# A change to a kernel

A Trainium2 kernel in raw Bass. Each change is traced through the code before it is run; then its result is given, and at the end why.

## The inputs

From the reference program:

~~~python
kernel_name = 'mk_decoder_preln_d1_seqx_r2_07b9dd'
~~~

The reference program's inputs, by name, type and shape:

~~~text
x: float32 [2, 2048, 512]
ctx_1024: float32 [2, 154, 512]
L0_attn_w_qkv: float32 [512, 1536]
L0_attn_proj_matrix: float32 [16, 32, 128]
L0_attn_w_out: float32 [512, 512]
L0_attn_b_out: float32 [512]
L0_xattn_Wq: float32 [512, 512]
L0_xattn_bq: float32 [512]
L0_xattn_Wk: float32 [512, 512]
L0_xattn_bk: float32 [512]
L0_xattn_Wv: float32 [512, 512]
L0_xattn_bv: float32 [512]
L0_xattn_Wo: float32 [512, 512]
L0_xattn_bo: float32 [512]
L0_ffn_router_w: float32 [512, 8]
L0_ffn_w_gate: float32 [8, 512, 256]
L0_ffn_w_up: float32 [8, 512, 256]
L0_ffn_w_down: float32 [8, 256, 512]
L0_ffn_ws_gate: float32 [512, 512]
L0_ffn_ws_up: float32 [512, 512]
L0_ffn_ws_down: float32 [512, 512]
~~~

## The kernel

This version passes the check below. Parts that the changes do not touch are left out, as marked.

~~~python
import itertools
from contextlib import ExitStack
import concourse.bass as bass
import numpy as np
from concourse import mybir
F32 = mybir.dt.float32
F32R = mybir.dt.float32r
BF16 = mybir.dt.bfloat16
ALU = mybir.AluOpType
ACT = mybir.ActivationFunctionType
AX = mybir.AxisListType
P = 128
HI, LO = 0, 1
PASSES = ((HI, HI), (HI, LO), (LO, HI))
D = 512
C = D // P
H = 16
HD = D // H
HG = P // HD
G = H // HG
F = 128
TB = 512
TT = TB // P
KEYS = 154
KREM = KEYS - P
KPAD = 32
E = 8
# ... lines 28 to 31 left out
UNIT = 2 * C * FE + FT * D
# ... lines 33 to 46 left out
def x3_slot(stage, n):
    first = UNIT + n % X3_SLOTS * X3_PART
# ... lines 49 to 55 left out
        self.jobs, self.banks, self.n = jobs, banks, len(jobs)
        self.n_act = sum(a for _, a, _ in jobs)
# ... lines 58 to 66 left out
def constants():
    ident = np.eye(P, dtype=np.float32)
    quad = np.arange(P) // HD
    key = np.arange(P) % HD
    mask = (quad[:, None] == np.arange(HG)).astype(np.float32)
    mask_keys = mask * (key < KREM)[:, None]
    one_col = np.zeros((P, G, HD), np.float32)
    rem_ones = np.zeros((P, G, P), np.float32)
    spread = np.zeros((P, G, P), np.float32)
    for g in range(G):
        one_col[:, g, g] = 1
        for p in range(P):
# ... lines 79 to 96 stand in the diff
    BLK = a["x"].shape[1] // TB
    NBLK = NB * BLK
# ... lines 99 to 101 left out
    q_dram = nc.dram_tensor("q_scratch", [NBLK, 2, HD, H * TB], F32).ap()
    x1_dram = nc.dram_tensor("x1_scratch", [NBLK, P, TT * D], F32).ap()
    xq_dram = nc.dram_tensor("xq_scratch", [NBLK, 2, P, C * TB], F32).ap()
    x3_dram = nc.dram_tensor("x3_scratch", [NBLK, P, C * TB], F32).ap()
    with ExitStack() as whole:
# ... lines 107 to 109 left out
        with ExitStack() as linear:
            kv_w = linear.enter_context(nc.sbuf_tensor("kv_w", [P, NB, H, HD], F32))
            ks_w = linear.enter_context(nc.sbuf_tensor("ks_w", [P, NB, H, HD], F32))
# ... lines 113 to 124 left out
def project(nc, a, NBLK, BLK, x_blk, q_dram, ident, f_w, k3, q_in, kv_w, ks_w, half, stage):
    NB = NBLK // BLK
    STEPS = G * TT
    LAST = NBLK - 1
# ... lines 129 to 133 left out
    def body_jobs(i):
        m, jobs = i + 1, []
# ... lines 136 to 149 left out
    def plan(i):
        units = [(key, n) for key in body_jobs(i) for n in range(length(key))]
        steps = []
        for g in range(G):
            part = units[len(units) * g // G:len(units) * (g + 1) // G]
            pieces = []
            for key, group in itertools.groupby(part, lambda unit: unit[0]):
                ns = [n for _, n in group]
# ... lines 158 to 163 left out
    JOBS = [(0, "T", t) for t in range(TT)]
# ... lines 165 to 168 left out
    ACT_AT, DVE_AT, n_act, n_dve = {}, {}, 0, 0
    for key in JOBS:
        n_act += key[1] in ("T", "Q", "K", "V")
        n_dve += key[1] != "V"
        ACT_AT[key], DVE_AT[key] = n_act, n_dve
    with ExitStack() as ctx:
        def sb(name, shape, dt=F32):
            return ctx.enter_context(nc.sbuf_tensor("pr_" + name, shape, dt))
        def sem(name):
            return ctx.enter_context(nc.semaphore("pr_" + name))
# ... lines 179 to 196 left out
        f_in, next_in, const_in, const_set = sem("f_in"), sem("next_in"), sem("const_in"), sem("const_set")
# ... lines 198 to 210 left out
        with nc.Block() as block:
            @block.sync
            def _(sp):
                def load_x(m):
                    if m:
                        sp.wait_ge(filled, POS[(m - 1, "T", TT - 1)] + 1)
                    sp.dma_start(x[:], x_blk[m]).then_inc(x_in, 16)
# ... lines 218 to 355 left out
                def norm(m, t):
                    dve.wait_ge(rstd_set, m + 1)
                    nc.vector.tensor_scalar(x[:, t], x[:, t], mv[:, t, 0:1], rstd[:, t:t + 1],
                                            ALU.subtract, ALU.mult).then_inc(xn_set, 1)
# ... lines 360 to 530 left out
def attend_linear(nc, a, NBLK, BLK, x_blk, q_dram, x1_dram, xq_dram, ident, f_w, q3, q_in, kv_w, ks_w, half, stage):
    SLOTS, PER, QSLOTS, HBANKS, BANKS = 8, 2, 8, 3, 3
# ... lines 533 to 546 left out
    JOBS = []
# ... lines 548 to 554 left out
    with ExitStack() as ctx:
        def sb(name, shape, dt=F32):
            return ctx.enter_context(nc.sbuf_tensor("li_" + name, shape, dt))
        def sem(name):
            return ctx.enter_context(nc.semaphore("li_" + name))
        wo = sb("wo", [P, 2, C, D], F32R)
        wq = sb("wq", [P, 2, C, D], F32R)
        spread = sb("spread", [P, G, P], F32R)
# ... lines 563 to 579 left out
        bank = [ctx.enter_context(nc.psum_tensor(f"li_bank{n}", [P, 512], F32)) for n in range(BANKS)]
        p_num = ctx.enter_context(nc.psum_tensor("li_p_num", [P, 512], F32))
        p_den = ctx.enter_context(nc.psum_tensor("li_p_den", [P, 512], F32))
        const_in, next_in, spread_set = sem("const_in"), sem("next_in"), sem("spread_set")
# ... lines 584 to 595 left out
        xb_set, stats_set, aggr_set = sem("xb_set"), sem("stats_set"), sem("aggr_set")
# ... lines 597 to 607 left out
        with nc.Block() as block:
            @block.sync
            def _(sp):
                def load_q(b, g):
                    sp.wait_ge(h_full, H * (b - 1) + HG * (g + 1))
                    load_group(sp, q_dram, b, g, q3, q_in[g])
# ... lines 614 to 678 left out
                def take_num(b, g):
                    act.wait_ge(num_full, G * b + g + 1)
                    if b:
                        act.wait_ge(norm_lo, G * (b - 1) + g + 1)
                    nc.scalar.copy(num[:, g], p_num[:]).then_inc(num_taken, 1)
# ... lines 684 to 691 left out
                def reciprocal_high(i, n):
                    cols = slice(n * TB // 2, (n + 1) * TB // 2)
                    act.wait_ge(recip_set, 2 * i + n + 1)
                    nc.scalar.copy(rec[:, HI, cols], den[:, 1, cols]).then_inc(rec_hi, 1)
                def normalised(i, g):
                    if g == 0:
                        act.wait_ge(o_full, TT * i) if i else None
                    act.wait_ge(r_taken, G * i + g + 1)
                    nc.scalar.copy(u_att[:, HI, g], num[:, g]).then_inc(norm_hi, 1)
                def turned(i, t):
                    if t == 0 and i:
                        act.wait_ge(xq_full, G * i)
                    act.wait_ge(t_full, TT * i + t + 1)
                    nc.scalar.copy(u_ln[:, HI, :, t * P:(t + 1) * P],
                                   bank_of(i, "T", t)[:].rearrange("p (c n) -> p c n", c=C)).then_inc(turn_hi, 1)
# ... lines 707 to 770 left out
            def _(dve):
# ... lines 772 to 775 left out
                def normalise(i, g):
                    dve.wait_ge(num_taken, G * i + g + 1)
                    dve.wait_ge(r_full, G * i + g + 1)
                    nc.vector.tensor_tensor(num[:, g], num[:, g], bank_of(i, "R", g)[:], ALU.mult).then_inc(r_taken, 1)
                def add_out(i, t):
# ... lines 781 to 783 left out
                    nc.vector.tensor_tensor(x[:, t], x[:, t], bank_of(i, "O", t)[:], ALU.add).then_inc(o_taken, 1)
# ... lines 785 to 791 left out
                def norm(i, t):
                    n = TT * i + t
                    dve.wait_ge(rstd_set, n + 1)
                    if n >= 2:
                        dve.wait_ge(t_full, n - 1)
                    nc.vector.tensor_scalar(xn[:, t % 2], x[:, t], mv[:, t, 0:1], rstd[:, t:t + 1],
                                            ALU.subtract, ALU.mult).then_inc(xn_set, 1)
                def turned(i, t):
                    part = slice(t * P, (t + 1) * P)
                    dve.wait_ge(turn_hi, TT * i + t + 1)
                    nc.vector.tensor_tensor(u_ln[:, LO, :, part], bank_of(i, "T", t)[:].rearrange("p (c n) -> p c n", c=C),
                                            u_ln[:, HI, :, part].bitcast(F32), ALU.subtract).then_inc(turn_lo, 1)
# ... lines 804 to 816 left out
                def query(m, g):
                    dve.wait_ge(xq_hi, G * m + g + 1)
                    nc.vector.scalar_tensor_tensor(xq[:, g % 2, LO], bank_of(m, "XQ", g)[:], bq[:, g:g + 1],
                                                   xq[:, g % 2, HI].bitcast(F32), ALU.add, ALU.subtract)\
                        .then_inc(xq_taken, 1)
                def slot(i, s, ahead, now, behind):
                    first, second = [(lambda h=h: head(i + 1, h)) if ahead else (lambda: None)
                                     for h in range(PER * s, PER * (s + 1))]
                    if i == -1 and s == SLOTS - 1:
                        dve.wait_ge(const_in, 48)
                        nc.vector.tensor_copy(spread[:], spread_raw).then_inc(spread_set, 1)
                    if s == 1 and now:
                        reciprocal(i, 1)
                    if s == 6 and now:
# ... lines 831 to 855 stand in the diff
                        dve.wait_ge(wo_hi, 1)
# ... lines 857 to 870 left out
            def _(pe):
                def bank_free(key):
                    n = POS[key] - BANKS
                    if n >= 0:
                        m, kind, index = JOBS[n]
# ... lines 876 to 883 left out
                def attend_group(b, g):
                    n = G * b + g
                    pe.wait_ge(qp_set, H * b + HG * (g + 1))
                    slot_of = lambda j: qp[:, (HG * n + j) % QSLOTS]
# ... lines 888 to 899 left out
                def spread_out(i, g):
# ... lines 901 to 904 left out
                        mm = nc.tensor.matmul(bank_of(i, "R", g)[:], spread[:, g], rec[:, s], start=(s == HI),
                                              stop=(s == LO))
# ... lines 907 to 916 left out
                        mm = nc.tensor.matmul(bank_of(i, "O", t)[:], u_att[:, s, g, t * P:(t + 1) * P], wo[:, m, g],
                                              start=(n == 0), stop=(n == MM - 1))
                    if hi == MM:
                        mm.then_inc(o_full, 1)
                def transposes(i, t):
                    bank_free((i, "T", t))
                    pe.wait_ge(xn_set, TT * i + t + 1)
                    for c in range(C):
                        mm = nc.tensor.transpose(bank_of(i, "T", t)[:, c * P:(c + 1) * P], xn[:, t % 2, c * P:(c + 1) * P],
                                                 ident[:])
                    mm.then_inc(t_full, 1)
# ... lines 928 to 940 left out
                def slot(i, s, ahead, now, behind):
                    for h in range(PER * s, PER * (s + 1) if ahead else 0):
                        head(i + 1, h)
                    for job in PLAN[s]:
# ... lines 945 to 947 left out
                        {"XQ": queries, "ND": attend_group, "R": spread_out, "O": out_proj, "T": transposes}[job[0]](
                            m, *job[1:])
                turns(slot)
def attend_cross(nc, a, NB, BLK, x1_dram, xq_dram, x2_dram, x3_dram, ident, half, stage):
    SU = HG + 1
    SLOTS = 2 * SU
    NBLK = NB * BLK
# ... lines 955 to 988 stand in the diff
    POS = {key: n for n, key in enumerate(JOBS)}
    BANKS, SBANKS = 3, 2
    ON_ACT = [n for n, key in enumerate(JOBS) if key[1] in ("T", "MT")]
    DVE_AT, ACT_AT, n_act = {}, {}, 0
    for n, key in enumerate(JOBS):
        n_act += n in ON_ACT
        DVE_AT[key], ACT_AT[key] = n + 1 - n_act, n_act
    with ExitStack() as ctx:
        def sb(name, shape, dt=F32):
            return ctx.enter_context(nc.sbuf_tensor("cr_" + name, shape, dt))
# ... lines 999 to 1006 stand in the diff
        rem_ones = sb("rem_ones", [P, G, P])
        spread = sb("spread", [P, G, P], F32R)
# ... lines 1009 to 1012 left out
        q3 = sb("q3", [ROWS, QRING, HG, TB], F32R)
        u = sb("u", [P, 2, C, TB], F32R)
        xn = sb("xn", [P, 2, D])
        ring = sb("ring", [P, SLOTS, TB])
# ... lines 1017 to 1025 left out
        mxt = sb("mxt", [H, TB], F32R)
        CTXW = P + KPAD + P
        ctx_t = sb("ctx_t", [P, C, CTXW])
        bv = sb("bv", [P, D])
        bank = [ctx.enter_context(nc.psum_tensor(f"cr_bank{n}", [P, 512], F32)) for n in range(BANKS)]
        s_bank = [ctx.enter_context(nc.psum_tensor(f"cr_s_bank{n}", [P, 512], F32)) for n in range(SBANKS)]
# ... lines 1032 to 1039 stand in the diff
        filled, dve_read, act_read, s_full, s_read = (sem("filled"), sem("dve_read"), sem("act_read"), sem("s_full"),
                                                      sem("s_read"))
        heads_used, num_full, num_taken = sem("heads_used"), sem("num_full"), sem("num_taken")
        den_full, den_set, rec_set, recip_set = sem("den_full"), sem("den_set"), sem("rec_set"), sem("recip_set")
        rec_hi = sem("rec_hi")
        norm_hi, norm_lo, mx_in = sem("norm_hi"), sem("norm_lo"), sem("mx_in")
# ... lines 1046 to 1059 stand in the diff
            return (G * i + g) % QRING
        with nc.Block() as block:
            @block.sync
            def _(sp):
                def load_context(b):
                    sp.dma_start(ctx_t[:], a["ctxT"][b].rearrange("(c p) n -> p c n", p=P)).then_inc(ctx_in, 16)
                def load_q(i, g):
                    n = G * i + g
                    if n >= QRING:
                        sp.wait_ge(s_full, SU * (n - QRING + 1))
                    src = xq_dram[i].rearrange("s (j d) (g t) -> s d g j t", j=HG, g=G)
                    for r, s in enumerate((HI, LO, HI)):
# ... lines 1072 to 1089 stand in the diff
                    sp.wait_ge(act_read, ACT_AT[(i, "T", TT - 1)])
                    sp.dma_start(x3_dram[i], x3[:].rearrange("p g t -> p (g t)")).then_inc(x3_out, 16)
                def load_x(i):
                    if i:
                        sp.wait_ge(x2_out, 16 * i)
                        sp.wait_ge(xn_set, TT * i)
                    sp.dma_start(x[:].rearrange("p t d -> p (t d)"), x1_dram[i]).then_inc(x_in, 16)
                load_context(0)
# ... lines 1098 to 1123 stand in the diff
                        sp.dma_start(stage[:, 0:UNIT], a["units"][0]).then_inc(next_in, 16)
                        sp.wait_ge(v_set, 2 * NB)
# ... lines 1126 to 1134 stand in the diff
                sp.wait_ge(next_in, 16 * (1 + X3_SLOTS))
                sp.wait_ge(x2_out, 16 * NBLK)
                sp.wait_ge(x3_out, 16 * NBLK)
# ... lines 1138 to 1148 stand in the diff
                    cols = slice(n * TB // 2, (n + 1) * TB // 2)
# ... lines 1150 to 1152 left out
                def add_bias(i, t):
                    if t == 0:
                        pool.wait_ge(x_in, 16 * (i + 1))
                    nc.gpsimd.tensor_tensor(x[:, t], x[:, t], bias[:], ALU.add).then_inc(xb_set, 1)
                pool.wait_ge(spread_set, 1)
# ... lines 1158 to 1173 left out
            def _(act):
                def context(b, groups=range(G)):
# ... lines 1176 to 1181 left out
                def weights(i, g, lo=0, hi=SU):
# ... lines 1183 to 1188 left out
                    for j in range(lo, hi):
                        act.wait_ge(s_full, SU * n + j + 1)
                        nc.scalar.activation(ring[:, SU * (n % 2) + j], s_bank[(SU * n + j) % SBANKS][:], ACT.Exp,
                                             scale=float(HD) ** -0.5).then_inc(s_read, 1)
                def take_num(i, g):
                    act.wait_ge(num_full, G * i + g + 1)
                    if i:
                        act.wait_ge(norm_lo, G * (i - 1) + g + 1)
                    nc.scalar.copy(num[:, g], p_num[g % 2][:]).then_inc(num_taken, 1)
                def reciprocal_high(i, n):
                    cols = slice(n * TB // 2, (n + 1) * TB // 2)
                    act.wait_ge(recip_set, 2 * i + n + 1)
                    nc.scalar.copy(rec[:, HI, cols], den[:, 1, cols]).then_inc(rec_hi, 1)
                def normalised(i, groups=range(G)):
# ... lines 1203 to 1210 stand in the diff
                        nc.scalar.copy(x3[:, :, t * P:(t + 1) * P],
                                       bank_of(i, "T", t)[:].rearrange("p (c n) -> p c n", c=C)).then_inc(act_read, 1)
                def maxima_out(i):
                    act.wait_ge(filled, POS[(i, "MT")] + 1)
                    if i:
                        act.wait_ge(mx_in, 16 * G * i)
                    nc.scalar.copy(mxt[:], bank_of(i, "MT")[0:H, :]).then_inc(act_read, 1)
                    act.wait_ge(act_read, ACT_AT[(i, "MT")])
# ... lines 1219 to 1224 left out
                for i in range(NBLK):
                    if i == 0:
                        context(0)
# ... lines 1228 to 1259 stand in the diff
                        normalised(i - 1, (2, 3))
                        weights(i, 2, 4, SU)
# ... lines 1262 to 1272 stand in the diff
                normalised(NBLK - 1)
# ... lines 1274 to 1281 stand in the diff
                            .then_inc(dve_read, 1)
                def context_values(b):
                    dve.wait_ge(filled, POS[(b, "CV", 0)] + 1)
                    nc.vector.tensor_tensor(v_w[:, b], bank_of(b, "CV", 0)[:], bv[:], ALU.add).then_inc(dve_read, 1)
                    dve.wait_ge(filled, POS[(b, "CV", 1)] + 1)
                    nc.vector.tensor_tensor(v_tmp, bank_of(b, "CV", 1)[:], bv[:], ALU.add).then_inc(dve_read, 1)
                    dve.wait_ge(dve_read, DVE_AT[(b, "CV", 1)])
                    nc.vector.tensor_tensor(v_rem[:, b, 0:2], v_tmp[:, 0:D // 2].rearrange("p (g j d) -> p g j d", g=2, j=HG),
                                            mask_keys(), ALU.mult).then_inc(v_set, 1)
                    nc.vector.tensor_tensor(v_rem[:, b, 2:4], v_tmp[:, D // 2:D].rearrange("p (g j d) -> p g j d", g=2, j=HG),
                                            mask_keys(), ALU.mult).then_inc(v_set, 1)
                def mask_keys():
                    return small[:, HG:2 * HG].rearrange("p (g j d) -> p g j d", g=1, d=1).broadcast_to([P, 2, HG, HD])
                def maximum(i, g, n):
# ... lines 1296 to 1302 left out
                    src = bank_of(i, "MX", g, n)[:, 0:len(pieces) * KEYS].rearrange("p (n k) -> p n k", k=KEYS)
# ... lines 1304 to 1307 left out
                def maxima(units):
                    for i, _, g, n in units:
                        maximum(i, g, n)
                def divide(i):
# ... lines 1312 to 1314 left out
                    for n in range(2):
                        cols = slice(n * TB // 2, (n + 1) * TB // 2)
                        nc.vector.reciprocal(den[:, 1, cols], den[:, 0, cols]).then_inc(recip_set, 1)
                def normalise(i):
                    for g in range(G):
                        dve.wait_ge(num_taken, G * i + g + 1)
                        dve.wait_ge(filled, POS[(i, "R", g)] + 1)
# ... lines 1322 to 1331 stand in the diff
                    nc.vector.tensor_copy(pause[:], half[:, 0:1])
# ... lines 1333 to 1335 left out
                def norm(i, t):
                    dve.wait_ge(rstd_set, TT * i + t + 1)
                    if t >= 2:
                        dve.wait_ge(filled, POS[(i, "T", t - 2)] + 1)
                    nc.vector.tensor_scalar(xn[:, t % 2], x[:, t], mv[:, t, 0:1], rstd[:, t:t + 1],
                                            ALU.subtract, ALU.mult).then_inc(xn_set, 1)
                dve.wait_ge(w_hi, 1)
                nc.vector.tensor_tensor(wo[:, LO], wo_raw, wo[:, HI].bitcast(F32), ALU.subtract).then_inc(w_lo, 1)
# ... lines 1344 to 1403 stand in the diff
                def bank_free(*key):
                    n = POS[key] - BANKS
                    if n >= 0 and n in ON_ACT:
                        pe.wait_ge(act_read, ACT_AT[JOBS[n]])
                    elif n >= 0:
                        pe.wait_ge(dve_read, DVE_AT[JOBS[n]])
                def context_keys(b, g):
                    if g == 0:
                        pe.wait_ge(ctx_in, 16 * (b + 1))
                    bank_free(b, "CK", g)
                    for c in range(C):
                        mm = nc.tensor.matmul(bank_of(b, "CK", g)[:, 0:KW], wk[:, c, g * P:(g + 1) * P],
                                              ctx_t[:, c, 0:KW], start=(c == 0), stop=(c == C - 1))
                    mm.then_inc(filled, 1)
                def context_values(b, n):
                    bank_free(b, "CV", n)
                    for c in range(C):
                        mm = nc.tensor.matmul(bank_of(b, "CV", n)[:], ctx_t[:, c, n * KW:n * KW + P], wv[:, c],
                                              start=(c == 0), stop=(c == C - 1))
                    mm.then_inc(filled, 1)
                def maximum(i, g, n):
# ... lines 1425 to 1428 left out
                    if g == 0 and n == 0 and i % BLK == 0:
# ... lines 1430 to 1436 stand in the diff
                    for i, _, g, n in units:
                        maximum(i, g, n)
                def turn_maxima(i):
                    bank_free(i, "MT")
                    pe.wait_ge(dve_read, DVE_AT[(i, "MX", G - 1, MU - 1)])
                    for t in range(TT):
                        mm = nc.tensor.transpose(bank_of(i, "MT")[:, t * P:(t + 1) * P], mxp[:, t], ident[:])
                    mm.then_inc(filled, 1)
# ... lines 1445 to 1461 stand in the diff
                    score(i, g, 1)
                    maxima(units[0:2])
                    score(i, g, 2)
                    score(i, g, 3)
                    maxima(units[2:4])
                    score(i, g, 4)
                    maxima(units[4:6])
                def slot(i, g, j):
                    return ring[:, SU * ((G * i + g) % 2) + j]
                def dens_heads(i, g):
                    pe.wait_ge(s_read, SU * (G * i + g) + HG)
# ... lines 1473 to 1496 left out
                def attend(i, g):
# ... lines 1498 to 1503 left out
                def spread_out(i):
# ... lines 1505 to 1507 left out
                            mm = nc.tensor.matmul(bank_of(i, "R", g)[:, cols], spread[:, g], rec[:, s, cols],
                                                  start=(s == HI), stop=(s == LO), skip_group_check=True)
# ... lines 1510 to 1528 left out
                        mm = nc.tensor.matmul(bank_of(i, "O", t)[:], u[:, s, g, t * P:(t + 1) * P], wo[:, m, g],
                                              start=(n == 0), stop=(n == 3 * G - 1))
                    if hi == 3 * G:
                        mm.then_inc(filled, 1)
                def transposes(i, t):
                    bank_free(i, "T", t)
                    pe.wait_ge(xn_set, TT * i + t + 1)
                    for c in range(C):
                        mm = nc.tensor.transpose(bank_of(i, "T", t)[:, c * P:(c + 1) * P],
                                                 xn[:, t % 2, c * P:(c + 1) * P], ident[:])
                    mm.then_inc(filled, 1)
                def out_tile(i, t, units):
                    out_proj(i, t, 0, 6)
                    maxima(units)
# ... lines 1543 to 1571 stand in the diff
                        dens_heads(i - 1, G - 1)
                        score(i, 0, 2)
                        score(i, 0, 3)
# ... lines 1575 to 1619 stand in the diff
                    out_tile(NBLK - 1, t, [])
                for t in range(TT):
                    transposes(NBLK - 1, t)
def experts(nc, a, NB, BLK, x2_dram, x3_dram, out_bat, ident, stage):
    NT = BLK * TT
    WG, WU, WD = 0, C * FE, 2 * C * FE
    with ExitStack() as ctx:
        def sb(name, shape, dt=F32):
            return ctx.enter_context(nc.sbuf_tensor("ex_" + name, shape, dt))
        def sem(name):
            return primed(ctx, nc, sems, "ex_" + name)
# ... lines 1631 to 1645 left out
        lower = sb("lower", [P, E * E])
# ... lines 1647 to 1931 left out
~~~

## The check

Each version is built for the chip and then run in the instruction-level simulator with its race detector on. The run must end, and the outputs must be finite and agree with the reference within bounds. A version can fail by a data race, a semaphore race, a deadlock, NaN or inf, wrong values, a read of memory that it has not written, or a refusal by the build. The simulator fills memory that was never written with NaN and refuses most reads of bytes that still belong to an earlier tile.

## Change 1, to the kernel above

~~~diff
--- before.py
+++ after.py
@@ -79,18 +79,13 @@
             if key[p] < KREM:
                 rem_ones[p, g, 32 * quad[p] + g] = 1
             spread[32 * quad[p] + g, g, p] = 1
-    k_rest = np.zeros((3 * HD + 1, H, P), np.float32)
-    for h in range(H):
-        k_rest[3 * HD, h, HD * (h % HG):HD * (h % HG) + HD] = -1
-    minus_row = np.full((1, H * KEYS), -1, np.float32)
     lower = np.zeros((P, E, E), np.float32)
     for e in range(E):
         lower[:, e, :e] = 1
     small = np.concatenate([mask, mask_keys], 1)
     return {
         "ident": ident, "small": small, "one_col": one_col.reshape(P, -1), "rem_ones": rem_ones.reshape(P, -1),
-        "spread": spread.reshape(P, -1), "k_rest": k_rest.reshape(3 * HD + 1, -1),
-        "minus_row": minus_row, "lower": lower.reshape(P, -1),
+        "spread": spread.reshape(P, -1), "lower": lower.reshape(P, -1),
     }
 def decoder_kernel(nc, a, out):
     NB = a["x"].shape[0]
@@ -831,25 +826,29 @@
                         add_out(i, 3)
                     if i == -1:
                         bend(PER * s + 1)
+                    if s == 2 and behind:
+                        query(i - 1, 1)
+                    if s == 2 and now:
+                        normalise(i, 0)
                     first()
                     if s == 1 and behind:
                         query(i - 1, 0)
-                    if s == 2 and behind:
-                        query(i - 1, 1)
                     if s == 3 and behind:
                         query(i - 1, 2)
-                    if s == 7 and behind:
-                        query(i - 1, 3)
                     if s == 0 and now:
                         reciprocal(i, 0)
                     if s == 2 and now:
-                        for g in range(G):
-                            normalise(i, g)
+                        normalise(i, 1)
+                        normalise(i, 2)
                     if s == 4 and now:
                         add_out(i, 0)
                     if s == 6 and now:
                         norm(i, 2)
+                    if s == 6 and behind:
+                        query(i - 1, 3)
                     second()
+                    if s == 2 and now:
+                        normalise(i, 3)
                     if s == 6 and now:
                         norm(i, 3)
                     if i == -1 and s == 4:
@@ -955,34 +954,24 @@
     QRING = 6
     K3 = 3 * HD
     ROWS = K3 + 1
+    KW = P + KPAD
     PIECES = [[(t, j) for j in range(3)] for t in range(TT)] + [[(t, 3) for t in range(3)], [(3, 3)]]
     MU = len(PIECES)
     mx = lambda i, g: [(i, "MX", g, u) for u in range(MU)]
-    FIRST = lambda i: i % BLK == 0
-    LAST = lambda i: i % BLK == BLK - 1
-    every = lambda i: [key for g in range(G) for key in mx(i, g)]
-    ahead = lambda i, g: [] if LAST(i) else mx(i + 1, g)
+    ahead = lambda i, g: mx(i + 1, g) if i + 1 < NBLK else []
+    FETCH = lambda i: i % BLK == BLK - 2 and i + BLK < NBLK
     def turn_jobs(i):
-        o, t = (lambda n: [(i - 1, "O", n)]), [(i - 1, "T", n) for n in range(TT)]
-        spread_jobs = [(i - 1, "R", g) for g in range(G)]
-        keys, values = (lambda b: [(b, "CK", g) for g in range(G)]), (lambda b: [(b, "CV", n) for n in range(2)])
-        jobs = []
-        if i == 0:
-            jobs += keys(0) + values(0) + every(0) + [(0, "MT")]
-        elif FIRST(i):
-            e = every(i)
-            jobs += e[0:4] + spread_jobs
-            for n in range(TT):
-                jobs += e[4 + 5 * n:6 + 5 * n] + o(n) + e[6 + 5 * n:9 + 5 * n]
-            jobs += [(i, "MT")] + t
-        fetch = LAST(i) and i + 1 < NBLK
+        one = lambda kind, *ns: [(i - 1, kind, n) for n in ns] if i else []
+        keys = lambda b, *ns: [(b, "CK", g) for g in ns]
+        values = lambda b: [(b, "CV", n) for n in range(2)]
+        b = i // BLK + 1
+        jobs = keys(0, *range(G)) + values(0) + [key for g in range(G) for key in mx(0, g)] + [(0, "MT")] if i == 0 else []
         m = ahead(i, 2)
-        jobs += ahead(i, 0) + (keys(i // BLK + 1) if fetch else [])
-        if FIRST(i):
-            return jobs + ahead(i, 1) + m + ahead(i, 3) + [(i + 1, "MT")]
-        jobs += spread_jobs + ahead(i, 1) + (values(i // BLK + 1) if fetch else [])
-        jobs += m[0:2] + o(0) + m[2:5] + o(1) + m[5:6] + ahead(i, 3) + o(2) + o(3)
-        return jobs + ([] if LAST(i) else [(i + 1, "MT")]) + t
+        jobs += ahead(i, 0) + one("R", *range(G)) + ahead(i, 1)
+        jobs += m[0:2] + one("O", 0) + m[2:5] + one("O", 1) + m[5:6] + ahead(i, 3) + one("O", 2)
+        jobs += [(i + 1, "MT")] if i + 1 < NBLK else []
+        jobs += (keys(b, 0, 1) if FETCH(i) else []) + one("O", 3) + (keys(b, 2, 3) if FETCH(i) else [])
+        return jobs + one("T", 0, 1) + (values(b) if FETCH(i) else []) + one("T", 2, 3)
     JOBS = [key for i in range(NBLK) for key in turn_jobs(i)]
     JOBS += [(NBLK - 1, "R", g) for g in range(G)] + [(NBLK - 1, "O", t) for t in range(TT)]
     JOBS += [(NBLK - 1, "T", t) for t in range(TT)]
@@ -999,8 +988,7 @@
         def sem(name):
             return ctx.enter_context(nc.semaphore("cr_" + name))
         wo = sb("wo", [P, 2, C, D], F32R)
-        k_main = sb("k_main", [ROWS, H, KEYS], F32R)
-        k_rest = sb("k_rest", [ROWS, H, P], F32R)
+        k_w = sb("k_w", [ROWS, NB, H, KW], F32R)
         v_w = sb("v_w", [P, NB, D])
         v_rem = sb("v_rem", [P, NB, G, HG, HD])
         one_col = sb("one_col", [P, G, HD])
@@ -1032,8 +1020,8 @@
         p_num = [ctx.enter_context(nc.psum_tensor(f"cr_p_num{n}", [P, 512], F32)) for n in range(2)]
         p_den = ctx.enter_context(nc.psum_tensor("cr_p_den", [P, 512], F32))
         w_hi, w_lo, const_in, late_in, zero_set = sem("w_hi"), sem("w_lo"), sem("const_in"), sem("late_in"), sem("zero_set")
-        next_in, ctx_in, raw_in = sem("next_in"), sem("ctx_in"), sem("raw_in")
-        k_init, spread_set = sem("k_init"), sem("spread_set")
+        next_in, ctx_in = sem("next_in"), sem("ctx_in")
+        k_zero, k_row, spread_set = sem("k_zero"), sem("k_row"), sem("spread_set")
         k_hi, v_set, k_in = sem("k_hi"), sem("v_set"), sem("k_in")
         x_in, x2_out, x3_out = sem("x_in"), sem("x2_out"), sem("x3_out")
         q_in = [sem(f"q_in{n}") for n in range(QRING)]
@@ -1046,14 +1034,11 @@
         xb_set, stats_set, aggr_set, var_set = sem("xb_set"), sem("stats_set"), sem("aggr_set"), sem("var_set")
         rstd_set, xn_set = sem("rstd_set"), sem("xn_set")
         wk, wv, wo_raw = [staged(stage, n) for n in range(3)]
-        KW = P + KPAD
         late = stage[:, 2 * C * D:3 * C * D]
         k_nat = late[:, 0:2 * G * KW].bitcast(F32R).rearrange("p (s g k) -> p s g k", s=2, g=G)
         v_tmp = late[:, 2 * G * KW:2 * G * KW + D]
-        flat = ring[:].rearrange("p n t -> p (n t)")
-        rest_raw, row_raw = flat[0:ROWS, 0:H * P], flat[K3:ROWS, H * P:H * P + H * KEYS]
         spread_raw = xn[:, 0].rearrange("p (g n) -> p g n", g=G)
-        K_DMAS = 2 * 3 * HG
+        K_DMAS = 3 * HG
         def bank_of(*key):
             return bank[POS[key] % BANKS]
         def slot_of(i, g):
@@ -1072,18 +1057,12 @@
                         sp.dma_start(q3[r * HD:(r + 1) * HD, n % QRING].bitcast(F32), src[s, :, g]).then_inc(q_in[n % QRING], 16)
                 def place_keys(b):
                     sp.wait_ge(dve_read, DVE_AT[(b, "CK", G - 1)])
-                    if b:
-                        sp.wait_ge(s_full, G * SU * BLK * b)
-                    else:
-                        sp.wait_ge(k_init, 2)
+                    if b == 0:
+                        sp.wait_ge(k_zero, NB)
                     for r, s in enumerate((HI, HI, LO)):
-                        rows = slice(r * HD, (r + 1) * HD)
                         for j in range(HG):
-                            src = k_nat[j * HD:(j + 1) * HD, s].bitcast(F32)
-                            sp.dma_start(k_main[rows].rearrange("p (g j) k -> p g j k", j=HG)[:, :, j].bitcast(F32),
-                                         src[:, :, 0:KEYS]).then_inc(k_in, 16)
-                            sp.dma_start(k_rest[rows].rearrange("p (g j) k -> p g j k", j=HG)[:, :, j, j * HD:(j + 1) * HD]
-                                         .bitcast(F32), src[:, :, P:KW]).then_inc(k_in, 16)
+                            sp.dma_start(k_w[r * HD:(r + 1) * HD, b].rearrange("p (g j) k -> p g j k", j=HG)[:, :, j, 0:KEYS]
+                                         .bitcast(F32), k_nat[j * HD:(j + 1) * HD, s, :, 0:KEYS].bitcast(F32)).then_inc(k_in, 16)
                 def stores(i):
                     sp.wait_ge(dve_read, DVE_AT[(i, "O", TT - 1)])
                     sp.dma_start(x2_dram[i], x[:].rearrange("p t d -> p (t d)")).then_inc(x2_out, 16)
@@ -1098,26 +1077,25 @@
                 sp.dma_start(bk[:], a["bkT"]).then_inc(const_in, 16)
                 sp.dma_start(small[:], a["small"]).then_inc(const_in, 16)
                 sp.dma_start(bv[:], a["bv"].broadcast_to([P, D])).then_inc(const_in, 16)
-                sp.dma_start(rest_raw, a["k_rest"]).then_inc(raw_in, 16)
-                sp.dma_start(row_raw, a["minus_row"]).then_inc(raw_in, 16)
-                for g in range(G):
-                    load_q(0, g)
+                load_q(0, 0)
+                load_q(0, 1)
+                place_keys(0)
+                load_q(0, 2)
+                load_q(0, 3)
                 for dst, src in ((one_col[:], "one_col"), (rem_ones[:], "rem_ones"), (spread_raw, "spread")):
                     sp.dma_start(dst.rearrange("p g n -> p (g n)"), a[src]).then_inc(late_in, 16)
                 sp.dma_start(bias[:], a["bo"].broadcast_to([P, D])).then_inc(late_in, 16)
-                place_keys(0)
                 load_q(1, 0)
                 load_q(1, 1)
                 load_x(0)
                 for i in range(NBLK):
-                    if FIRST(i) and i:
-                        stores(i - 1)
-                        load_x(i)
                     for n in (4 * i + 6, 4 * i + 7, 4 * i + 8, 4 * i + 9):
                         if n < G * NBLK:
                             load_q(n // G, n % G)
-                    if i % BLK == 1 and i + BLK < NBLK:
+                    if i % BLK == 0 and i + BLK < NBLK:
                         load_context(i // BLK + 1)
+                    if FETCH(i):
+                        place_keys(i // BLK + 1)
                     if i == NBLK - 2:
                         sp.wait_ge(dve_read, DVE_AT[(NB - 1, "CV", 1)])
                         sp.wait_ge(k_in, 16 * K_DMAS * NB)
@@ -1126,9 +1104,7 @@
                         sp.wait_ge(x3_out, 16 * 2)
                         for n in range(X3_SLOTS):
                             sp.dma_start(x3_slot(stage, n), x3_part(x3_dram, n)).then_inc(next_in, 16)
-                    if LAST(i) and i + 1 < NBLK:
-                        place_keys(i // BLK + 1)
-                    if not FIRST(i):
+                    if i:
                         stores(i - 1)
                         load_x(i)
                 stores(NBLK - 1)
@@ -1138,11 +1114,11 @@
             @block.gpsimd
             def _(pool):
                 nc.gpsimd.memset(mxp[:], 0.0).then_inc(zero_set, 1)
-                pool.wait_ge(raw_in, 32)
-                nc.gpsimd.tensor_copy(k_rest[:].rearrange("p h k -> p (h k)"), rest_raw).then_inc(k_init, 1)
-                pool.wait_ge(k_init, 1)
-                nc.gpsimd.tensor_copy(k_main[K3:ROWS].rearrange("p h k -> p (h k)"), row_raw).then_inc(k_init, 1)
-                pool.wait_ge(k_init, 2)
+                for b in range(NB):
+                    nc.gpsimd.memset(k_w[:, b].bitcast(F32), 0.0).then_inc(k_zero, 1)
+                pool.wait_ge(k_zero, NB)
+                nc.gpsimd.memset(k_w[K3:ROWS, :, :, 0:KEYS].bitcast(F32), -1.0).then_inc(k_row, 1)
+                pool.wait_ge(k_row, 1)
                 pool.wait_ge(late_in, 64)
                 nc.gpsimd.tensor_copy(spread[:], spread_raw).then_inc(spread_set, 1)
                 def reciprocal_low(i, n):
@@ -1203,8 +1179,8 @@
                     for g in groups:
                         act.wait_ge(dve_read, DVE_AT[(i, "R", g)])
                         nc.scalar.copy(u[:, HI, g], num[:, g]).then_inc(norm_hi, 1)
-                def turned(i):
-                    for t in range(TT):
+                def turned(i, tiles=range(TT)):
+                    for t in tiles:
                         if t == 0 and i:
                             act.wait_ge(x3_out, 16 * i)
                         act.wait_ge(filled, POS[(i, "T", t)] + 1)
@@ -1228,32 +1204,15 @@
                         maxima_out(0)
                         weights(0, 0)
                         weights(0, 1)
-                    elif FIRST(i):
-                        take_num(i - 1, G - 1)
-                        reciprocal_high(i - 1, 0)
-                        reciprocal_high(i - 1, 1)
-                        normalised(i - 1)
-                        maxima_out(i)
-                        turned(i - 1)
-                        weights(i, 0)
-                        weights(i, 1)
+                        take_num(0, 0)
+                        weights(0, 2)
                     else:
                         weights(i, 0)
                         reciprocal_high(i - 1, 0)
                         take_num(i - 1, G - 1)
                         weights(i, 1, 0, 2)
                         reciprocal_high(i - 1, 1)
-                        fetch = LAST(i) and i + 1 < NBLK
-                        if fetch:
-                            context(i // BLK + 1, (0, 1))
-                        weights(i, 1, 2, 4)
-                        if fetch:
-                            context(i // BLK + 1, (2, 3))
-                        weights(i, 1, 4, SU)
-                    if FIRST(i):
-                        take_num(i, 0)
-                        weights(i, 2)
-                    else:
+                        weights(i, 1, 2, SU)
                         weights(i, 2, 0, 2)
                         normalised(i - 1, (0, 1))
                         weights(i, 2, 2, 4)
@@ -1262,11 +1221,15 @@
                         take_num(i, 0)
                     take_num(i, 1)
                     weights(i, 3)
-                    if not LAST(i):
+                    if i + 1 < NBLK:
                         maxima_out(i + 1)
+                    if FETCH(i):
+                        context(i // BLK + 1)
+                    if i:
+                        turned(i - 1, (0, 1))
                     take_num(i, 2)
-                    if not FIRST(i):
-                        turned(i - 1)
+                    if i:
+                        turned(i - 1, (2, 3))
                 take_num(NBLK - 1, G - 1)
                 reciprocal_high(NBLK - 1, 0)
                 reciprocal_high(NBLK - 1, 1)
@@ -1274,8 +1237,8 @@
                 turned(NBLK - 1)
             @block.vector
             def _(dve):
-                def context_keys(b):
-                    for g in range(G):
+                def context_keys(b, groups=range(G)):
+                    for g in groups:
                         dve.wait_ge(k_hi, G * b + g + 1)
                         nc.vector.scalar_tensor_tensor(k_nat[:, LO, g], bank_of(b, "CK", g)[:, 0:KW], bk[:, g:g + 1],
                                                        k_nat[:, HI, g].bitcast(F32), ALU.add, ALU.subtract)\
@@ -1322,10 +1285,11 @@
                         nc.vector.tensor_tensor(num[:, g], num[:, g], bank_of(i, "R", g)[:], ALU.mult)\
                             .then_inc(dve_read, 1)
                 def add_out(i, t):
-                    n = TT * i + t
-                    dve.wait_ge(xb_set, n + 1)
+                    dve.wait_ge(xb_set, TT * i + t + 1)
                     dve.wait_ge(filled, POS[(i, "O", t)] + 1)
                     nc.vector.tensor_tensor(x[:, t], x[:, t], bank_of(i, "O", t)[:], ALU.add).then_inc(dve_read, 1)
+                def moments(i, t):
+                    n = TT * i + t
                     dve.wait_ge(dve_read, DVE_AT[(i, "O", t)])
                     nc.vector.bn_stats(stats[:, t], x[:, t]).then_inc(stats_set, 1)
                     dve.wait_ge(stats_set, n + 1)
@@ -1344,60 +1308,51 @@
                 dve.wait_ge(const_in, 48)
                 dve.wait_ge(w_lo, 1)
                 for i in range(NBLK):
-                    m = ahead(i, 2)
+                    m, m3 = ahead(i, 2), ahead(i, 3)
                     if i == 0:
                         context_keys(0)
                         context_values(0)
-                        maxima(every(0))
-                        maxima(ahead(0, 0))
-                    elif FIRST(i):
-                        e = every(i)
-                        divide(i - 1)
-                        maxima(e[0:4])
-                        normalise(i - 1)
-                        for t in range(TT):
-                            maxima(e[4 + 5 * t:6 + 5 * t])
-                            add_out(i - 1, t)
-                            maxima(e[6 + 5 * t:9 + 5 * t])
-                            if t in (1, 2):
-                                norm(i - 1, t - 1)
-                        norm(i - 1, 2)
-                        norm(i - 1, 3)
-                        maxima(ahead(i, 0))
-                    else:
-                        divide(i - 1)
-                        maxima(ahead(i, 0))
-                        if LAST(i) and i + 1 < NBLK:
-                            context_keys(i // BLK + 1)
-                        normalise(i - 1)
+                        for g in range(G):
+                            maxima(mx(0, g))
+                        for g in range(G):
+                            maxima(ahead(0, g))
+                        continue
+                    divide(i - 1)
+                    maxima(ahead(i, 0))
+                    normalise(i - 1)
                     maxima(ahead(i, 1))
-                    if FIRST(i):
-                        maxima(m)
-                        maxima(ahead(i, 3))
-                        continue
-                    if LAST(i) and i + 1 < NBLK:
-                        context_values(i // BLK + 1)
-                    maxima(m[0:2])
+                    maxima(m[0:3])
                     add_out(i - 1, 0)
-                    maxima(m[2:5])
+                    maxima(m[3:5])
+                    moments(i - 1, 0)
+                    maxima(m[5:6])
+                    add_out(i - 1, 1)
+                    maxima(m3[0:2])
+                    moments(i - 1, 1)
+                    maxima(m3[2:4])
                     norm(i - 1, 0)
-                    add_out(i - 1, 1)
-                    maxima(m[5:6])
-                    maxima(ahead(i, 3))
+                    maxima(m3[4:6])
                     norm(i - 1, 1)
                     add_out(i - 1, 2)
+                    moments(i - 1, 2)
+                    if FETCH(i):
+                        context_keys(i // BLK + 1, (0, 1))
                     add_out(i - 1, 3)
+                    moments(i - 1, 3)
+                    if FETCH(i):
+                        context_keys(i // BLK + 1, (2, 3))
                     norm(i - 1, 2)
                     norm(i - 1, 3)
+                    if FETCH(i):
+                        context_values(i // BLK + 1)
                 divide(NBLK - 1)
                 normalise(NBLK - 1)
                 add_out(NBLK - 1, 0)
-                add_out(NBLK - 1, 1)
-                norm(NBLK - 1, 0)
-                add_out(NBLK - 1, 2)
-                norm(NBLK - 1, 1)
-                add_out(NBLK - 1, 3)
-                norm(NBLK - 1, 2)
+                moments(NBLK - 1, 0)
+                for t in range(1, TT):
+                    add_out(NBLK - 1, t)
+                    moments(NBLK - 1, t)
+                    norm(NBLK - 1, t - 1)
                 norm(NBLK - 1, 3)
             @block.tensor
             def _(pe):
@@ -1430,7 +1385,8 @@
                         pe.wait_ge(k_in, 16 * K_DMAS * (i // BLK + 1))
                     for at, (t, j) in enumerate(PIECES[n]):
                         mm = nc.tensor.matmul(bank_of(i, "MX", g, n)[:, at * KEYS:(at + 1) * KEYS],
-                                              q3[0:K3, slot_of(i, g), j, t * P:(t + 1) * P], k_main[0:K3, g * HG + j],
+                                              q3[0:K3, slot_of(i, g), j, t * P:(t + 1) * P],
+                                              k_w[0:K3, i // BLK, g * HG + j, 0:KEYS],
                                               start=True, stop=True, skip_group_check=True)
                     mm.then_inc(filled, 1)
                 def maxima(units):
@@ -1445,17 +1401,20 @@
                 def score(i, g, j):
                     n = SU * (G * i + g)
                     if g == 0 and j == 0:
+                        if i == 0:
+                            pe.wait_ge(k_row, 1)
                         pe.wait_ge(mx_in, 16 * G * (i + 1))
                     if n + j >= SBANKS:
                         pe.wait_ge(s_read, n + j - SBANKS + 1)
                     out = s_bank[(n + j) % SBANKS][:]
                     if j < HG:
-                        mm = nc.tensor.matmul(out, k_main[:, g * HG + j, 0:P], q3[:, slot_of(i, g), j], start=True,
+                        mm = nc.tensor.matmul(out, k_w[:, i // BLK, g * HG + j, 0:P], q3[:, slot_of(i, g), j], start=True,
                                               stop=True)
                     else:
                         for h in range(HG):
-                            mm = nc.tensor.matmul(out, k_rest[:, g * HG + h], q3[:, slot_of(i, g), h], start=(h == 0),
-                                                  stop=(h == HG - 1))
+                            mm = nc.tensor.matmul(out[h * HD:(h + 1) * HD], k_w[:, i // BLK, g * HG + h, P:KW].bitcast(F32),
+                                                  q3[:, slot_of(i, g), h].bitcast(F32), start=True, stop=True,
+                                                  skip_group_check=True)
                     mm.then_inc(s_full, 1)
                 def scores(i, g, units):
                     score(i, g, 0)
@@ -1543,29 +1502,18 @@
                     out_proj(i, t, 6, 3 * G)
                 pe.wait_ge(w_lo, 1)
                 for i in range(NBLK):
-                    m, b = ahead(i, 2), i // BLK
+                    m, b = ahead(i, 2), i // BLK + 1
                     if i == 0:
                         for g in range(G):
                             context_keys(0, g)
                         for n in range(2):
                             context_values(0, n)
-                        maxima(every(0))
+                        for g in range(G):
+                            maxima(mx(0, g))
                         turn_maxima(0)
                         pe.wait_ge(late_in, 64)
                         pe.wait_ge(spread_set, 1)
                         scores(0, 0, [])
-                    elif FIRST(i):
-                        e = every(i)
-                        attend(i - 1, G - 1)
-                        maxima(e[0:4])
-                        spread_out(i - 1)
-                        for t in range(TT):
-                            out_tile(i - 1, t, e[4 + 5 * t:6 + 5 * t])
-                            maxima(e[6 + 5 * t:9 + 5 * t])
-                        turn_maxima(i)
-                        for t in range(TT):
-                            transposes(i - 1, t)
-                        scores(i, 0, [])
                     else:
                         score(i, 0, 0)
                         score(i, 0, 1)
@@ -1575,45 +1523,44 @@
                         dens_rest(i - 1, G - 1)
                         score(i, 0, 4)
                         nums(i - 1, G - 1)
-                    if LAST(i) and i + 1 < NBLK:
-                        score(i, 1, 0)
-                        score(i, 1, 1)
-                        context_keys(b + 1, 0)
-                        context_keys(b + 1, 1)
-                        score(i, 1, 2)
-                        score(i, 1, 3)
-                        context_keys(b + 1, 2)
-                        context_keys(b + 1, 3)
-                        score(i, 1, 4)
-                    else:
-                        scores(i, 1, ahead(i, 0))
-                    if FIRST(i):
-                        pe.wait_ge(v_set, 2 * (b + 1))
+                    scores(i, 1, ahead(i, 0))
+                    if i % BLK == 0:
+                        pe.wait_ge(v_set, 2 * b)
                     attend(i, 0)
-                    if not FIRST(i):
+                    if i:
                         spread_out(i - 1)
                     scores(i, 2, ahead(i, 1))
-                    if LAST(i) and i + 1 < NBLK:
-                        context_values(b + 1, 0)
-                        context_values(b + 1, 1)
                     attend(i, 1)
-                    if FIRST(i):
-                        maxima(m)
-                    else:
+                    if i:
                         out_tile(i - 1, 0, m[0:2])
                         maxima(m[2:3])
                         out_tile(i - 1, 1, m[3:5])
                         maxima(m[5:6])
+                    else:
+                        maxima(m)
                     scores(i, 3, ahead(i, 3))
-                    if not FIRST(i):
+                    if i:
                         out_tile(i - 1, 2, [])
+                    if i + 1 < NBLK:
+                        turn_maxima(i + 1)
+                    if FETCH(i):
+                        context_keys(b, 0)
+                        context_keys(b, 1)
+                    if i:
                         out_tile(i - 1, 3, [])
-                    if not LAST(i):
-                        turn_maxima(i + 1)
+                    if FETCH(i):
+                        context_keys(b, 2)
+                        context_keys(b, 3)
+                    if i:
+                        transposes(i - 1, 0)
+                        transposes(i - 1, 1)
                     attend(i, 2)
-                    if not FIRST(i):
-                        for t in range(TT):
-                            transposes(i - 1, t)
+                    if FETCH(i):
+                        context_values(b, 0)
+                        context_values(b, 1)
+                    if i:
+                        transposes(i - 1, 2)
+                        transposes(i - 1, 3)
                 attend(NBLK - 1, G - 1)
                 spread_out(NBLK - 1)
                 for t in range(TT):
~~~

### Trace

1. The hunks in order.
 - `constants()`: drops `k_rest` and `minus_row`.
 - Linear stage, DVE `slot`: moves `query(i-1,1)`, `query(i-1,3)` and the four `normalise` calls around `first()` and `second()`; `xq_taken`, `r_taken`.
 - Cross stage, `turn_jobs`: new JOBS order, so new `POS`, `DVE_AT`, `ACT_AT` and bank numbers; `FETCH` replaces FIRST/LAST.
 - Buffers: `k_w [97, NB, 16, 160]` F32R replaces `k_main` and `k_rest`; semaphores `k_zero` and `k_row` replace `raw_in` and `k_init`; `K_DMAS` goes from 24 to 12.
 - SP: `place_keys`, load order, `stores`. Pool: memsets of `k_w`. ACT: `turned` split in halves, `context` moved.
 - DVE: `add_out` split from `moments`, new order of units in a turn. PE: `maximum` and `score` read `k_w`; the remainder score becomes four 32-row outputs; new turn order.

2. Who writes `k_w` before it is read? Pool zeroes every b (`k_zero` reaches NB), waits `k_zero, NB`, then writes -1 in row 96, columns 0:154. `place_keys(0)` waits `k_zero, NB` and writes only rows 0:96, so it shares no bytes with the row memset. Later calls follow that wait on SP. `maximum` waits `16 * K_DMAS * (b+1)` = 192 for b=0, and 3 * 4 DMAs of 16 give 192. `score(0,0,0)` waits `k_row, 1`. Columns 154:160 stay zero, so those scores are 0 and exp is 1, finite. They are masked by `rem_ones` and `mask_keys`. The buffer closes.

3. Is the remainder matmul legal? Stationary `k_w[:, b, head, 128:160]` has 97 rows and 32 columns; the output is `out[32h:32h+32]`, starting at 0, 32, 64, 96. The Trainium skill's TensorE page puts the column tile at the output's start partition, in multiples of 32. `start=True` on each h clears the bank only in its own quadrant, per the PSUM page, so the four groups do not disturb each other. Both operands are bitcast to F32, so dtypes agree. Closed.

4. Space: with NB=2, `k_w` takes 2*16*160*4 = 20480 bytes against 9856 + 8192 = 18048 before, growth of 2432 bytes. The total is not printed, so no sum can be formed.

5. Does PE follow JOBS in a turn i >= 1? PE issues ahead0, R0..3, ahead1, then `out_tile(i-1,0,m[0:2])`, m2, `out_tile(i-1,1,m[3:5])`, m5, ahead3, O2, MT, CK0, CK1, O3, CK2, CK3, T0, T1, CV, T2, T3. `filled` rises at the end of each `out_tile`, so the order is m0 m1 O0 m2 m3 m4 O1 m5, then ahead3. `turn_jobs` gives `m[0:2] + O0 + m[2:5] + O1 + m[5:6] + ahead(i, 3) + O2`. They agree.

6. Does DVE follow JOBS? `DVE_AT[key]` is `n + 1 - n_act`, the rank among jobs not on ACT, so it assumes DVE reads in JOBS order. The new DVE text is `maxima(m[0:3])`, `add_out(i-1,0)`, `maxima(m[3:5])`, `moments(0)`, `maxima(m[5:6])`, `add_out(i-1,1)`, `maxima(m3[0:2])`. Its order is m0 m1 m2 O0 m3 m4 m5 O1. Two pairs are swapped against JOBS: O0 with m2, and O1 with m5. The removed code had `maxima(m[0:2])`, `add_out`, `maxima(m[2:5])`, `add_out`, `maxima(m[5:6])`, which agreed.

7. First swap. Let m1 be rank k. Table: O0 = k+1, m2 = k+2. Actual: m2 = k+1, O0 = k+2. Who reuses O0's bank? With BANKS = 3 it is the job three later, m4, whose `bank_free` waits `dve_read >= k+1`, which m2 alone satisfies. Does anything earlier on PE cover O0? O1 is at O0+4, so its `bank_free` names m2 and waits k+2. By then, in actual order, both m2 and O0 have been read. The first half of O1 is issued before m3 and m4, and its bank must be freed before its first write, so m4 is behind that wait. `moments(0)` waits only k+1, yet m3's fill is also behind the k+2 wait, and DVE needs that fill before reading m3. So O0's write of `x` is ordered before `bn_stats`. This swap is covered.

8. Second swap, at i=1. Let m4 be rank q. Table: O1 = q+1, m5 = q+2. Actual: m5 = q+1, O1 = q+2. The job at POS(O1)+3 is the second unit of `ahead(i,3)`, call it a1, in the same bank as O1 (`POS % 3`). Its `bank_free` reads `pe.wait_ge(dve_read, DVE_AT[JOBS[n]])` with JOBS[n] = O1, value q+1. The completion of m5 meets it, and `add_out(i-1,1)` is still to come on DVE.

9. Is there another PE wait that covers it, as in step 7? After `out_tile(i-1,1)` PE issues m5 (bank of m3, at or below q), then `scores(i,3,...)`. Scores 0 and 1 wait `s_read`, raised by ACT's `weights`; ACT's earlier `take_num` waits `num_full` and `norm_lo`, which come from the previous block's normalisation and not from O1. Then a0 waits on m4, value q, and a1 waits q+1. No wait for q+2 stands before a1. The first to ask for q+2 is a2, whose bank held m5, and that is too late.

10. Does anything force DVE to finish O1 before a1? `add_out` still waits `xb_set` and `filled`, then reads the bank in a `[P, 512]` `tensor_tensor`. Meanwhile a1 writes columns of that bank by matmul with `start=True`. These are TensorE and VectorE on one bank in all quadrants with nothing ordering them. The PSUM page of the Trainium skill calls this a collision with no arbitration, and O1's values may be overwritten before they are read. The printed part of `maximum` does not show its reduction, but a dve_read increment per MX job is what `turn_maxima` counts on.

11. A second effect: `moments(i-1,1)` waits `DVE_AT[O1]` = q+1, already met by m5, so `bn_stats` of `x[:,1]` has no wait on the add that wrote it. The fills of a0 and a1 do not imply q+2 either. The VectorE page says AWS's compiler treats a same-engine read after write as needing a semaphore. At the last turn `ahead` is empty, so the swaps vanish there; turns 1 to NBLK-2 have them.

12. Later units: DVE's O2, CK0, CK1, O3, CK2, CK3, CV follow JOBS, and ACT's MT, T0, T1, T2, T3 do too. SP at NBLK-2 waits `x3_out, 32`; stores 0 to NBLK-4 precede it, enough for NBLK of 5 or more. DVE's `continue` at i=0 skips any FETCH there, which needs BLK above 2. Neither size is printed as a number. The linear stage's PLAN is left out, so its moved calls cannot be closed or faulted.

13. Weighing: the count mismatch on O1 and m5 removes the only order between DVE's read of O1's bank and PE's next write, in turn 1 already, whatever the schedule. Size-dependent deadlocks rank below it. The forecast is a data race in a PSUM bank of the cross stage.

Verdict before the run: it fails with a data race (chance of passing: 6 in 100).

### Result

The version failed with a data race.

~~~text
PsumBankConflict: PSUM bank conflict (core 0): PE WRITE(cr_bank0) and the earlier DVE READ(cr_bank0) both use PSUM bank 0, partitions 0-31, and nothing orders them: the earlier instruction is DVE instruction #883 and engine PE is only synchronized with DVE instructions through #882.
Prior Instruction I-10969 : DVE TensorTensor wait:S[cr_filled]>=79 out=[dt.float32@cr_x_set+512:[[2048, 128], [1, 512]]] in=[dt.float32@cr_x_set+512:[[2048, 128], [1, 512]], dt.float32@cr_bank0_set:[[512, 128], [1, 512]]] op=AluOpType.add  update:S[cr_dve_read]++1
Current Instruction I-12321 :  PE Matmult wait:S[cr_dve_read]>=77 out=[dt.float32@cr_bank0_set:[[512, 128], [1, 154]]] in=[dt.float32r@cr_k_w_set+1920:[[5120, 96], [1, 154]], dt.float32r@cr_q3_set+10368:[[12288, 96], [1, 128]]] start_tensor_calc=True stop_tensor_calc=True tile_size=(128, 128) tile_position=(0, 0) 
~~~

## Trying a fix

Step 8 found this fault. `cr_filled>=79` is `POS` 78 plus one, the O1 add of turn 1 on `x[:, 1]`. `cr_dve_read>=77` is its `DVE_AT`, awaited by a1 at `POS` 81, also `cr_bank0`; m5, read early, meets it. Step 7's swap is mended too.

~~~diff
--- before.py
+++ after.py
@@ -1322,10 +1322,10 @@
                     normalise(i - 1)
                     maxima(ahead(i, 1))
-                    maxima(m[0:3])
+                    maxima(m[0:2])
                     add_out(i - 1, 0)
-                    maxima(m[3:5])
+                    maxima(m[2:5])
                     moments(i - 1, 0)
+                    add_out(i - 1, 1)
                     maxima(m[5:6])
-                    add_out(i - 1, 1)
                     maxima(m3[0:2])
                     moments(i - 1, 1)
~~~

DVE again reads m0 m1 O0 m2 m3 m4 O1 m5, the order of JOBS and of PE, so count 77 includes the O1 add, both for a1 and for `moments(i - 1, 1)`. No count or space changes, and every fill needed comes earlier on PE. The remaining risk is a fault in the fetch turn, the key placement or the left-out lines, which the run had not reached. Chance of passing: 82 in 100.

The patched version passed the check.

The patched version passed: its JOBS ranks and DVE's order agree again, which cures the fault; it was not run on a chip. The adds of O0 and O1 go back behind fewer maxima, so that part of the reordering is given up; the split of `moments` stays. The O0 line was not tested alone. The forecast counts key placement among what "the run had not reached", but `place_keys(0)` had run: block 0's maxima wait for `k_in`.

## Why change 1 failed

The rule is in the code: `DVE_AT` is a rank among the JOBS entries that are not in `ON_ACT`, and a wait for that count covers a job's read only if that read is among that many first increments. Before the change DVE read O1 ahead of m5, which protected the same `bank_free`.

The results on a chip could be wrong too (not run): the PSUM page says a TensorE write at the same time as a VectorE read of one bank and quadrant is not arbitrated, and the read mostly gets wrong data.

The trace in hindsight. The forecast was right. Steps 6, 8 and 9 decided it, with q = 76. Step 9 has one slip that changes nothing: it ascribes `num_full` to the previous block's normalisation, but `take_num(i, g)` waits `num_full` for block i's own numerators, and only `norm_lo` for block i - 1; neither comes from O1.

Step 7 rests partly on the left-out place of `bank_free` in `out_proj`; the first conflict reported is O1's, as it predicts. Step 11's second fault is absent from the patched version, where the 77th increment is the O1 add itself, so the wait of `moments` names it.

The printed strides give NB = 2. The reported `k_w` offset 1920 lies in batch 0 for block 2, so BLK is at least 3 and NBLK at least 6; both size doubts of step 12 close.

To carry over. When a consumer's instructions are reordered and waits use ranks in a producer-order list, recount the consumer's actual increments against that list for each swapped pair, then look for another wait that covers the bank's next writer and every other instruction that waits for that rank.
